# A change to a kernel

A Trainium2 kernel in raw Bass. Each change is traced through the code before it is run; then its result is given, and at the end why.

## The inputs

The reference program's inputs, by name, type and shape:

~~~text
L0_attn_x: float32 [8, 512, 128]
L0_attn_W_qkv: float32 [128, 384]
L0_attn_b_qkv: float32 [384]
L0_attn_W_out: float32 [128, 128]
L0_attn_b_out: float32 [128]
L0_ffn_gate_w: float32 [8, 128]
L0_ffn_w1: float32 [8, 512, 128]
L0_ffn_w2: float32 [8, 128, 512]
L0_ffn_w3: float32 [8, 512, 128]
L0_c: float32 [8, 128]
L0_wmod: float32 [128, 768]
~~~

## The kernel

This version passes the check below. Parts that the changes do not touch are left out, as marked.

~~~python
import concourse.bass as bass
from concourse import mybir
from contextlib import ExitStack
F32 = mybir.dt.float32
F32R = mybir.dt.float32r
BF16 = mybir.dt.bfloat16
I32, U32 = mybir.dt.int32, mybir.dt.uint32
ALU = mybir.AluOpType
ACT = mybir.ActivationFunctionType
AX = mybir.AxisListType
NB, L, D = 8, 512, 128
H, DK = 16, 8
T = NB * L
TB = L // 128
NT = T // 128
G, HG = 4, 4
E, FF = 8, 512
FB = FF // 128
NS = 2 * NT + E
SLOTS = NS * 128
EPS = 1e-5
SA, CA, GA, SB_, CB, GB = range(6)
BIG = 1e30
S_ROW = HG * DK
CONSTS, CONST_COLS = {}, 0
for _name, _cols in (("wout", D), ("gate_T", E), ("number", 128), ("before", 128), ("multiple", NT), ("partition", 1),
                     ("spare_row", NS), ("rank", NT * E)):
    CONSTS[_name] = (CONST_COLS, _cols)
    CONST_COLS += _cols
def clamp_gate(nc, dve, step, gate, sign, mag):
    step(nc.vector.tensor_scalar(sign, gate, 0.0, 2.0, ALU.is_ge, ALU.mult))
    step(nc.vector.tensor_scalar(mag, gate, -1.0, None, ALU.mult))
    step(nc.vector.tensor_tensor(mag, mag, gate, ALU.max))
    step(nc.vector.tensor_scalar(mag, mag, 0.25, None, ALU.max))
    step(nc.vector.scalar_tensor_tensor(gate, sign, -1.0, mag, ALU.add, ALU.mult))
def newton_rstd(nc, step, root, var, half):
    step(nc.vector.reciprocal(root, root))
    step(nc.vector.tensor_tensor(half, root, root, ALU.mult))
    step(nc.vector.tensor_tensor(half, half, var, ALU.mult))
    step(nc.vector.tensor_scalar(half, half, -0.5, 1.5, ALU.mult, ALU.add))
    step(nc.vector.tensor_tensor(root, root, half, ALU.mult))
def qkv_phase(nc, io, keep):
    ctx = ExitStack()
    with ctx:
        sb = lambda n, s, d=F32: ctx.enter_context(nc.sbuf_tensor("a_" + n, s, d))
        sem = lambda n: ctx.enter_context(nc.semaphore("a_" + n))
        ps = [ctx.enter_context(nc.psum_tensor(f"a_ps{i}", [128, 512], F32)) for i in range(8)]
        trans_ps, q_ps, k_ps, v_ps = ps[0:2], ps[2:4], ps[4:6], ps[6:8]
        mod, ident = keep["mod"], keep["ident"]
        csil = sb("csil", [128, NB])
        q_hi, q_lo, k_hi, k_lo = (keep[n] for n in ("q_hi", "q_lo", "k_hi", "k_lo"))
# ... lines 52 to 58 stand in the diff
        wqkv, wmod = sb("wqkv", [128, 3 * D]), sb("wmod", [128, 6 * D])
# ... lines 60 to 70 stand in the diff
        set_in, zeroed = sem("set_in"), sem("zeroed")
        one_rows = sb("one_rows", [128, 1])
        block = ctx.enter_context(nc.Block())
        @block.gpsimd
        def _(pool):
            v_aug = keep["v_aug"]
            pool.dma_start(keep["head_mask"][:], io["head_mask"]).then_inc(set_in, 16)
            pool.dma_start(one_rows[:], io["one_rows"]).then_inc(set_in, 16)
            nc.gpsimd.memset(keep["q_own"][:].bitcast(F32), 0.0)
            nc.gpsimd.memset(keep["q_pack"][:].bitcast(F32), 0.0)
            for part, value in ((slice(0, DK), 0.0), (slice(DK, 2 * DK), 1.0), (slice(2 * DK, 32), 0.0)):
                nc.gpsimd.memset(v_aug[:, :, :, :, part].rearrange("p a t j d -> p (a t j) d"), value)
            nc.gpsimd.memset(keep["k_pack"][:], 0.0).then_inc(zeroed, 1)
            pool.wait_ge(set_in, 32)
# ... lines 85 to 108 stand in the diff
                act.wait_ge(trans_done, b + 1)
                if not first:
                    act.wait_ge(v_done, b - 1)
                nc.scalar.activation(hT[:, par, :], trans_ps[par][:], ACT.Identity,
                                     bias=mod[:, SA, bass.ds(b, 1)], scale=mod[:, CA, bass.ds(b, 1)]).then_inc(hT_done, 1)
                cols = bass.ds(b * L, L)
                act.wait_ge(q_done, b + 1)
                nc.scalar.activation(q_hi[:, cols].bitcast(F32R), q_ps[par][:], ACT.Identity,
                                     bias=bias_qk[:, 0:1]).then_inc(hi_done, 1)
# ... lines 118 to 128 stand in the diff
            def step(ins):
# ... lines 130 to 185 stand in the diff
            for part in range(6):
                last = nc.tensor.matmul(ps[7][:, part * NB:(part + 1) * NB], wmod[:, part * D:(part + 1) * D],
                                        csil[:], start=True, stop=True)
            last.then_inc(mod_done, 1)
            pe.wait_ge(w_in, 64)
            pe.wait_ge(mod_copied, 1)
            def transpose_batch(b, par, first):
                pe.wait_ge(norm_done, b + 1)
                if not first:
                    pe.wait_ge(hT_done, b - 1)
                for t in range(TB):
                    last = nc.tensor.transpose(trans_ps[par][:, t * 128:(t + 1) * 128],
                                               norm[:, par, t, :], ident[:])
                last.then_inc(trans_done, 1)
            def project_batch(b, par, first):
# ... lines 201 to 206 stand in the diff
                    last = nc.tensor.matmul(v_ps[par][:, t * D:(t + 1) * D], hT[:, par, t * 128:(t + 1) * 128],
                                            wqkv[:, 2 * D:3 * D], start=True, stop=True)
                last.then_inc(v_done, 1)
            for first in (True,):
                transpose_batch(0, 0, first)
                transpose_batch(1, 1, first)
                project_batch(0, 0, first)
                project_batch(1, 1, first)
            with pe.Fori(1, NB // 2) as pair:
                for par in range(2):
                    transpose_batch(pair * 2 + par, par, False)
                for par in range(2):
                    project_batch(pair * 2 + par, par, False)
FILLS = [f for a in (0, 2) for f in (
    [(a, 3, 0)], [(a, 2, 0), (a, 0, 384)],
    [(a + 1, 3, 0)], [(a + 1, 2, 0), (a + 1, 0, 384)],
    [(a, 1, 0), (a + 1, 1, 256)])]
NF = len(FILLS)
KEY_COLS = {0: (0, 512), 1: (512, 384), 3: (896, 128)}
PAIR = 2560
SLOT_ORDER = "s0 t s1 f2 w0 f1 w1 f2 w2 w3 f2 s2 f1 s3 f2".split()
OWN_AT = (1, 3, 5, 7)
def attention_phase(nc, io, keep):
    ctx = ExitStack()
    with ctx:
        sb = lambda n, s, d=F32: ctx.enter_context(nc.sbuf_tensor("b_" + n, s, d))
        sem = lambda n: ctx.enter_context(nc.semaphore("b_" + n))
        pb = lambda n, w: ctx.enter_context(nc.psum_tensor("b_" + n, [128, w], F32))
        q_hi, q_lo, k_hi, k_lo = (keep[n] for n in ("q_hi", "q_lo", "k_hi", "k_lo"))
        q_bf, k_bf, v_all, ident = keep["q_bf"], keep["k_bf"], keep["v_all"], keep["ident"]
        q_own, q_pack, k_pack, v_aug = keep["q_own"], keep["q_pack"], keep["k_pack"], keep["v_aug"]
        head_mask, sums, den = keep["head_mask"], io["sums"], keep["den"]
        den_in, den_done, recip_out = sem("den_in"), sem("den_done"), sem("recip_out")
        k_own = sb("k_own", [128, 2, HG, L], F32R)
        probs = sb("probs", [128, 2, 2, PAIR])
        out_T = sb("out_T", [128, 2, L])
        neg_max = sb("neg_max", [HG, 2, L])
        row_max = sb("row_max", [128, 2, TB, HG])
        above_f = sb("above_f", [128, 128])
        ident_bf, above = sb("ident_bf", [128, 128], BF16), sb("above", [128, 128], BF16)
        ab_ps, c_ps, o_ps = pb("ab_ps", 2048), pb("c_ps", 512), pb("o_ps", 512)
        max_ps = [pb("max_ps0", 512), pb("max_ps1", 512)]
        const_in, const_cast, waited = sem("const_in"), sem("const_cast"), sem("waited")
        k_in = [sem(f"k_in{i}") for i in range(2)]
        q_in = [sem(f"q_in{i}") for i in range(2)]
        sums_out = [sem(f"sums_out{i}") for i in range(2)]
        q_own_done, fill_done, red_done = sem("q_own_done"), sem("fill_done"), sem("red_done")
        max_T_done, neg_done = sem("max_T_done"), sem("neg_done")
        own_pool, own_act = sem("own_pool"), sem("own_act")
        ab_done, c_done, exp_ab, exp_c = sem("ab_done"), sem("c_done"), sem("exp_ab"), sem("exp_c")
        masked, v_done, pv_done, o_copied = sem("masked"), sem("v_done"), sem("pv_done"), sem("o_copied")
        block = ctx.enter_context(nc.Block())
        U = NB * G
        PRO_FILLS = 2 * NF
        def batches(eng, slot):
            for g in range(G):
                slot(0, g, g)
            with eng.Fori(1, NB - 1) as b:
                for g in range(G):
                    slot(b, g, b * G + g)
            for g in range(G):
                slot(NB - 1, g, (NB - 1) * G + g)
        def ahead(u, n):
            return not isinstance(u, int) or u + n < U
        def first(u, n):
            return isinstance(u, int) and u < n
        def where(b, g, n):
            return b + (g + n) // G, (g + n) % G
# ... lines 275 to 283 left out
        def _(sp):
            sp.dma_start(above_f[:], io["above"]).then_inc(const_in, 16)
            def load(b, g):
                par, src, cols = g % 2, slice(S_ROW * g, S_ROW * (g + 1)), bass.ds(b * L, L)
                for slot, piece in ((1, k_hi), (2, k_lo), (3, k_hi)):
                    sp.dma_start(k_pack[S_ROW * slot:S_ROW * (slot + 1), par, :], piece[src, cols]).then_inc(k_in[par], 16)
                for slot, piece in ((1, q_hi), (2, q_hi), (3, q_lo)):
                    sp.dma_start(q_pack[S_ROW * slot:S_ROW * (slot + 1), par, :].bitcast(F32), piece[src, cols])\
# ... lines 292 to 294 left out
            def send_sums(b, g, u):
                sp.dma_start(sums[bass.ds(u * 128, 128), :], out_T[:, g % 2, :]).then_inc(sums_out[g % 2], 16)
# ... lines 297 to 323 left out
        def _(dve):
# ... lines 325 to 327 left out
            def own_head(b, g, j):
                rows = slice(S_ROW * g, S_ROW * (g + 1))
                nc.vector.tensor_scalar(q_own[rows, g, j, :], q_bf[rows, bass.ds(b * L, L)],
                                        head_mask[rows, j:j + 1], None, ALU.mult).then_inc(q_own_done, 1)
# ... lines 332 to 360 left out
        def _(pe):
            pe.wait_ge(const_cast, 2)
            def fill(bv, gv, v, f):
# ... lines 364 to 370 left out
                for j, i, c in FILLS[f]:
                    nc.tensor.matmul(bank[:, c:c + 128 * (i + 1)], q_own[:, gv, j, i * 128:(i + 1) * 128],
                                     k_bf[:, bass.ds(bv * L, 128 * (i + 1))], start=True, stop=False)
# ... lines 374 to 381 left out
            def scores(b, g, u, j):
                par, pair = g % 2, u * 2 + j // 2
# ... lines 384 to 390 left out
                for kt, (c, n) in KEY_COLS.items():
                    at = 1024 * (j % 2) + c
                    last = nc.tensor.matmul(ab_ps[:, at:at + n], k_own[:, par, j, kt * 128:(kt + 1) * 128],
                                            q_pack[:, par, L - n:L], start=True, stop=True)
                last.then_inc(ab_done, 1)
                if j % 2 == 0 and not (first(u, 1) and j == 0):
                    pe.wait_ge(exp_c, pair)
# ... lines 398 to 401 left out
            def weigh(u, par, kt):
                if kt == 0:
                    pe.wait_ge(masked, u * 10 + 10)
                    pe.wait_ge(v_done, u + 1)
                    if not first(u, 1):
                        pe.wait_ge(o_copied, u)
                for j in range(HG):
# ... lines 409 to 412 left out
                    last = nc.tensor.matmul(o_ps[32 * j:32 * j + 32, L - n:L], v_aug[:, par, kt, j, :],
# ... lines 414 to 442 left out
        def _(act):
            scale = DK ** -0.5
            def negate_max(v, par, bank):
                act.wait_ge(max_T_done, v + 1)
                nc.scalar.activation(neg_max[:, par, :].bitcast(F32R), max_ps[bank][0:HG, :], ACT.Copy,
                                     scale=-1.0).then_inc(neg_done, 1)
            def own_keys(b, g, u):
                act.wait_ge(k_in[g % 2], uses(b, g) * 48)
                for j in (2, 3):
                    nc.scalar.activation(k_own[:, g % 2, j, :], k_pack[:, g % 2, :], ACT.Copy,
                                         scale=head_mask[:, j:j + 1]).then_inc(own_act, 1)
            def augment(b, g, u):
                if not first(u, 2):
                    act.wait_ge(pv_done, u - 1)
                nc.scalar.activation(v_aug[:, g % 2, :, :, 0:DK],
                                     v_all[:, bass.ds(b * TB, TB), S_ROW * g:S_ROW * (g + 1)]
                                     .rearrange("p t (j d) -> p t j d", d=DK), ACT.Copy).then_inc(v_done, 1)
            def exps(b, g, u, pair):
                par = g % 2
                if pair == 0 and not first(u, 2):
                    act.wait_ge(pv_done, u - 1)
                for j in (0, 1):
                    act.wait_ge(ab_done, u * HG + 2 * pair + j + 1)
                    nc.scalar.activation(probs[:, par, pair, 1024 * j:1024 * (j + 1)], ab_ps[:, 1024 * j:1024 * (j + 1)],
                                         ACT.Exp, scale=scale).then_inc(exp_ab, 1)
                act.wait_ge(c_done, u * 2 + pair + 1)
                nc.scalar.activation(probs[:, par, pair, 2048:PAIR], c_ps[:], ACT.Exp, scale=scale).then_inc(exp_c, 1)
            def copy_sums(b, g, u):
# ... lines 471 to 473 left out
                nc.scalar.activation(out_T[:, g % 2, :], o_ps[:], ACT.Copy).then_inc(o_copied, 1)
# ... lines 475 to 491 left out
        def _(pool):
            def own_keys(b, g):
                pool.wait_ge(k_in[g % 2], uses(b, g) * 48)
                for j in (0, 1):
                    nc.gpsimd.tensor_tensor(k_own[:, g % 2, j, :], k_pack[:, g % 2, :],
                                            head_mask[:, j:j + 1].broadcast_to([128, L]), ALU.mult).then_inc(own_pool, 1)
# ... lines 498 to 501 left out
            def mask(b, g, u, pair):
                for j in (0, 1):
                    p = probs[:, g % 2, pair, 1024 * j:1024 * (j + 1)]
                    pool.wait_ge(exp_ab, u * HG + 2 * pair + j + 1)
# ... lines 506 to 508 left out
                pool.wait_ge(exp_c, u * 2 + pair + 1)
                pool.sem_inc(waited, 1)
                causal(probs[:, g % 2, pair, 2048:PAIR].rearrange("p (s n) -> p s n", s=2)[:, :, 0:128], 2)
# ... lines 512 to 520 left out
def route_phase(nc, io, keep):
    ctx = ExitStack()
    with ctx:
        sb = lambda n, s, d=F32: ctx.enter_context(nc.sbuf_tensor("c_" + n, s, d))
        sem = lambda n: ctx.enter_context(nc.semaphore("c_" + n))
        ps = [ctx.enter_context(nc.psum_tensor(f"c_ps{i}", [128, 512], F32)) for i in range(8)]
# ... lines 527 to 530 left out
        attn = sb("attn", [128, 2, L])
# ... lines 532 to 538 left out
        stats, mean_var = sb("stats", [128, 2, TB, 6]), sb("mean_var", [128, NT, 2])
        var, root, half = sb("var", [128, NT]), sb("root", [128, NT]), sb("half", [128, NT])
        norm, hT = sb("norm", [128, 2, TB, D]), sb("hT", [128, 2, L])
# ... lines 542 to 544 left out
        number_bf, before, ones = sb("number_bf", [128, 128], BF16), sb("before", [128, 128], BF16), sb("ones", [128, 128], BF16)
# ... lines 546 to 556 left out
        x_in = [sem(f"x_in{i}") for i in range(2)]
# ... lines 558 to 563 left out
        stats_done, aggr_done = sem("stats_done"), sem("aggr_done")
        chain, var_done, root_done = sem("dve_chain"), sem("var_done"), sem("root_done")
        h_done, trans_done = sem("h_done"), sem("trans_done")
        h_out = sem("h_out")
        hT_done, gate_done, logits_done = sem("hT_done"), sem("gate_done"), sem("logits_done")
        hi_done, lo_done = sem("hi_done"), sem("lo_done")
# ... lines 570 to 579 left out
        def weight_piece(piece):
            half_of, kind = slice(E // 2 * (piece // 4), E // 2 * (piece // 4 + 1)), piece % 4
# ... lines 582 to 584 left out
        def raw_piece(piece):
            half_of, kind = slice(E // 2 * (piece // 4), E // 2 * (piece // 4 + 1)), piece % 4
# ... lines 587 to 591 left out
        lanes = [a.bitcast(BF16).rearrange("p (t n) -> p t n", n=128)
                 for a in (flat4(norm), wout_ga[:].rearrange("p b c -> p (b c)"), ga_bias[:].rearrange("p b c -> p (b c)"), hT[:].rearrange("p a c -> p (a c)"))]
        @block.sync
        def _(sp):
            heads = sums.rearrange("(h r) n -> h r n", r=32)
            late = slice(H * EARLY, NB * H)
            def load_x(i):
                sp.dma_start(x1[:, NT // 2 * i:NT // 2 * (i + 1), :], io["x"][:, NT // 2 * i:NT // 2 * (i + 1), :]).then_inc(x_in[i], 16)
            def load_pv(b):
                sp.dma_start(pv[:, L * b:L * (b + 1)], heads[H * b:H * (b + 1), 0:DK, :]).then_inc(sums_in[b], 16)
            def load_recip(b):
                sp.dma_start(recip[:, L * b:L * (b + 1)],
                             recips[H * b:H * (b + 1), None, :].broadcast_to([H, DK, L])).then_inc(sums_in[b], 16)
# ... lines 605 to 627 left out
        def _(act):
            act.dma_start(consts[:], io["consts"]).then_inc(w_in, 16)
            act.dma_start(bias_out[:], io["bias_out"].partition_broadcast(128)).then_inc(w_in, 16)
            for part in range(3):
                act.wait_ge(parts_ps_done, part + 2)
                for i in range(2):
                    nc.scalar.activation(parts[:, part, 4 * i:4 * i + 4, :].rearrange("p b c -> p (b c)"), ps[2 + 2 * part + i][:],
                                         ACT.Copy).then_inc(parts_done, 1)
            def copy_hT(b):
                act.wait_ge(trans_done, b + 1)
                if b >= 2:
                    act.wait_ge(gate_done, b - 1)
                nc.scalar.activation(hT[:, b % 2, :], trans_ps[b % 2][:], ACT.Copy).then_inc(hT_done, 1)
            def copy_logits(b):
                act.wait_ge(gate_done, b + 1)
                nc.scalar.activation(logits[:, TB * b:TB * (b + 1), :].rearrange("p t e -> p (t e)"),
                                     gate_ps[b % 2][:, 0:TB * E], ACT.Copy).then_inc(logits_done, 1)
            def high_parts(piece):
                parts_of = weight_piece(piece)
                act.wait_ge(raw_in[piece], 16 * len(parts_of))
                for hi, lo in parts_of:
                    last = nc.scalar.activation(hi, lo.bitcast(F32), ACT.Copy)
                last.then_inc(hi_done, 1)
            def square_root(i):
                act.wait_ge(var_done, i + 1)
                nc.scalar.activation(root[:, NT // 2 * i:NT // 2 * (i + 1)], var[:, NT // 2 * i:NT // 2 * (i + 1)],
                                     ACT.Sqrt).then_inc(root_done, 1)
            square_root(0)
            for b in range(NB):
                if b == 2:
                    square_root(1)
# ... lines 659 to 666 left out
            for k in range(2):
                act.wait_ge(hot_done, k + 1)
                nc.scalar.activation(hot[k][:, :, 1, :], hot[k][:, :, 2, :], ACT.Copy, scale=partition).then_inc(by_part_done, 1)
        @block.gpsimd
        def _(pool):
# ... lines 672 to 674 left out
            def normalize_attention(b):
# ... lines 676 to 678 left out
                cols = slice(L * b, L * (b + 1))
                nc.gpsimd.tensor_tensor(attn[:, b % 2, :], pv[:, cols], recip[:, cols], ALU.mult).then_inc(attn_done, 1)
            def add_bias(b):
                pool.wait_ge(x_in[b // 4], 16)
                tiles = slice(TB * b, TB * (b + 1))
                nc.gpsimd.tensor_tensor(x1[:, tiles, :], x1[:, tiles, :],
                                        ga_bias[:, b:b + 1, :].broadcast_to([128, TB, D]), ALU.add).then_inc(biased, 1)
# ... lines 686 to 691 left out
            for piece in range(8):
                pool.wait_ge(hi_done, piece + 1)
                for hi, lo in weight_piece(piece):
                    nc.gpsimd.tensor_tensor(lo, lo.bitcast(F32), hi.bitcast(F32), ALU.subtract).then_inc(lo_done, 1)
            for k in range(2):
                pool.wait_ge(hot_done, k + 1)
                nc.gpsimd.tensor_tensor(hot[k][:, :, 0, :], hot[k][:, :, 2, :],
                                        number_bf[:, NT * k:NT * (k + 1), None].broadcast_to([128, NT, NS]),
                                        ALU.mult).then_inc(by_place_done, 1)
        @block.tensor
        def _(pe):
            for n, part in enumerate((GA, SB_, CB, GB)):
                for b in range(NB):
                    last = nc.tensor.matmul(ps[2 * n + b // 4][:, b % 4 * D:(b % 4 + 1) * D],
                                            mod[:, part, b:b + 1].broadcast_to([128, 128]), ident[:], start=True, stop=True)
# ... lines 707 to 710 left out
            def project(b, par, first):
# ... lines 712 to 714 left out
                for t in range(TB):
                    last = nc.tensor.matmul(proj_ps[par][:, t * D:(t + 1) * D], attn[:, par, t * 128:(t + 1) * 128],
                                            wout_ga[:, bass.ds(b, 1), :].rearrange("p a c -> p (a c)"),
                                            start=True, stop=True)
                last.then_inc(proj_done, 1)
            def transpose_batch(b, par, first):
# ... lines 721 to 726 left out
                last.then_inc(trans_done, 1)
# ... lines 728 to 735 left out
            def pairs(stages):
# ... lines 737 to 739 left out
                with pe.Fori(1, NB // 2) as pair:
                    for stage in stages:
                        for par in range(2):
                            stage(pair * 2 + par, par, False)
# ... lines 744 to 762 left out
        def _(dve):
            n = [0]
            def step(ins):
                n[0] += 1
                ins.then_inc(chain, 1)
                dve.wait_ge(chain, n[0])
            dve.wait_ge(w_in, W_IN)
            dve.wait_ge(parts_ps_done, 1)
            for factor, product, done in ((wout, wout_ga, wout_ga_done), (bias_out[:], ga_bias, ga_bias_done)):
                for i in range(2):
                    nc.vector.tensor_tensor(product[:, 4 * i:4 * i + 4, :], ps[i][:].rearrange("p (b c) -> p b c", c=D),
                                            factor[:, None, :].broadcast_to([128, 4, D]), ALU.mult).then_inc(done, 1)
            late = slice(H * EARLY, NB * H)
# ... lines 776 to 779 left out
            def residual(b):
                tiles = slice(TB * b, TB * (b + 1))
                dve.wait_ge(proj_done, b + 1)
                dve.wait_ge(biased, b + 1)
                nc.vector.tensor_tensor(x1[:, tiles, :], proj_ps[b % 2][:].rearrange("p (t c) -> p t c", c=D),
                                        x1[:, tiles, :], ALU.add).then_inc(x1_done, 1)
                dve.wait_ge(x1_done, b + 1)
                for t in range(TB):
                    last = nc.vector.bn_stats(stats[:, b % 2, t, :], x1[:, TB * b + t, :])
                last.then_inc(stats_done, 1)
                dve.wait_ge(stats_done, b + 1)
                for t in range(TB):
                    last = nc.vector.bn_aggr(mean_var[:, TB * b + t, :], stats[:, b % 2, t, :])
                last.then_inc(aggr_done, 1)
            def variance(i):
                half_of = slice(NT // 2 * i, NT // 2 * (i + 1))
                dve.wait_ge(aggr_done, NB // 2 * (i + 1))
                nc.vector.tensor_scalar(var[:, half_of], mean_var[:, half_of, 1], EPS, None, ALU.add).then_inc(var_done, 1)
            def inverse_root(i):
                half_of = slice(NT // 2 * i, NT // 2 * (i + 1))
                dve.wait_ge(root_done, i + 1)
                newton_rstd(nc, step, root[:, half_of], var[:, half_of], half[:, half_of])
            def second_norm(b):
                for t in range(TB):
                    at = TB * b + t
                    last = nc.vector.scalar_tensor_tensor(norm[:, b % 2, t, :], x1[:, at, :], mean_var[:, at, 0:1],
                                                          parts[:, P_CB, b, :], ALU.subtract, ALU.mult)
                step(last)
                for t in range(TB):
                    at = TB * b + t
                    last = nc.vector.scalar_tensor_tensor(h[:, at, :], norm[:, b % 2, t, :], root[:, at:at + 1],
                                                          parts[:, P_SB, b, :], ALU.mult, ALU.add)
# ... lines 812 to 816 left out
            inverse_root(0)
# ... lines 818 to 826 left out
            inverse_root(1)
# ... lines 828 to 830 left out
            wide = lambda a: a[:, :, None].broadcast_to([128, NT, E])
            tt, ts = nc.vector.tensor_tensor, nc.vector.tensor_scalar
            def first_of(hot, values, m):
                step(nc.vector.reduce_max(m, values, AX.X))
                step(tt(tmp[:], values, wide(m), ALU.is_equal))
                step(tt(tmp[:], tmp[:], rank, ALU.mult))
# ... lines 837 to 839 left out
            step(nc.vector.scalar_tensor_tensor(tmp2[:], one_hot[0][:], -3e38, logits[:], ALU.mult, ALU.add))
            first_of(one_hot[1][:], tmp2[:], top[1][:])
            chosen3 = chosen[:].rearrange("p (t e) -> p t e", e=E)
            nc.vector.tensor_tensor(chosen3, one_hot[0][:], one_hot[1][:], ALU.add).then_inc(chosen_done, 1)
            step(tt(diff[0][:], logits[:], wide(top[0]), ALU.subtract))
            nc.vector.engine_nop().then_inc(diff_done, 1)
            step(tt(diff[1][:], logits[:], wide(top[1]), ALU.subtract))
            step(ts(diff[1][:], diff[1][:], 0.0, None, ALU.min))
            nc.vector.engine_nop().then_inc(diff_done, 1)
# ... lines 849 to 852 left out
            at = 0
            for k in range(5):
                step(tt(tiles_of(1 - at, 0), tiles_of(at, 0), tiles_of(at, 1 << k), ALU.add))
                at = 1 - at
            counts = scan[at][:, PAD + NT - 1, :]
            by_tile = cmp[:, 0:E * NT].rearrange("p (e t) -> p e t", t=NT)
            step(tt(by_tile, counts[:, :, None].broadcast_to([128, E, NT]), multiple[:, None, :].broadcast_to([128, E, NT]), ALU.is_gt))
            step(nc.vector.reduce_sum(base[0][:, E:2 * E], by_tile, AX.X))
            for k in range(3):
                step(tt(base[(k + 1) % 2][:, E:2 * E], base[k % 2][:, E:2 * E], base[k % 2][:, E - (1 << k):2 * E - (1 << k)], ALU.add))
            first_tile = base[1][:, E - 1:2 * E - 1]
            place = scan[1 - at][:, PAD:PAD + NT, :]
            step(tt(place, slot_ps[:, 0:NT * E].rearrange("p (t e) -> p t e", e=E), tiles_of(at, 1), ALU.add))
            step(nc.vector.scalar_tensor_tensor(place, first_tile[:, None, :].broadcast_to([128, NT, E]), 128.0, place, ALU.mult, ALU.add))
            for k in range(2):
                step(tt(tmp[:], one_hot[k][:], place, ALU.mult))
# ... lines 869 to 874 left out
            def lane_one_hot(i):
                nc.vector.tensor_tensor(lanes[i], number_bf[:, None, :].broadcast_to([128, 16, 128]),
                                        lane_bf[:, 16 * i:16 * i + 16, None].broadcast_to([128, 16, 128]),
                                        ALU.is_equal).then_inc(lanes_done, 1)
            def tile_one_hot(k):
                nc.vector.tensor_tensor(hot[k][:, :, 2, :], number_bf[:, None, 0:NS].broadcast_to([128, NT, NS]),
                                        tile_bf[:, NT * k:NT * (k + 1), None].broadcast_to([128, NT, NS]),
# ... lines 882 to 890 left out
            step(tt(e_cmp, number[0:1, 0:NS, None].broadcast_to([1, NS, E]), first_tile[0:1, None, :].broadcast_to([1, NS, E]), ALU.is_ge))
            step(nc.vector.reduce_sum(ident_row[0:1, :], e_cmp, AX.X))
            step(ts(keep["expert_of"][:], ident_row[0:1, :], -1.0, None, ALU.add))
# ... lines 894 to 896 left out
            step(nc.vector.scalar_tensor_tensor(ident_row[:], place_no, 128.0, part_no, ALU.mult, ALU.add))
            step(ts(place_no, ident_row[:], float(T), -float(T), ALU.is_ge, ALU.mult))
            step(tt(keep["src"][:], ident_row[:], place_no, ALU.add))
            step(ts(used, used, -1.0, 1.0, ALU.mult, ALU.add))
            step(tt(used, used, spare_row[:], ALU.mult))
            step(tt(keep["dst"][:], ident_row[:], used, ALU.add))
def expert_phase(nc, io, keep, out):
    ctx = ExitStack()
    with ctx:
        sb = lambda n, s, d=F32: ctx.enter_context(nc.sbuf_tensor("d_" + n, s, d))
        sem = lambda n: ctx.enter_context(nc.semaphore("d_" + n))
        ps = [ctx.enter_context(nc.psum_tensor(f"d_ps{i}", [128, 512], F32)) for i in range(8)]
# ... lines 909 to 943 left out
        def tiles(eng, step):
            for n in range(BODY):
                step(Tile(0, n))
            with eng.Fori(1, NS // BODY - 1) as body:
# ... lines 948 to 966 left out
        def _(pool):
            def gather(i):
                nc.gpsimd.tensor_copy(src_now[:, i.place:i.place + 1], src[:, bass.ds(i.n, 1)]).then_inc(src_set, 1)
                pool.wait_ge(src_set, i.n + 1)
                pool.sem_inc(waited, 1)
                pool.indirect_dma_start(h[:, i.place, :], None, io["h_rows"],
                                        bass.IndirectOffsetOnAxis(ap=src_now[:, i.place:i.place + 1], axis=0)).then_inc(h_in[i.place], 16)
            def scatter(i):
                if i.past(RING):
                    pool.wait_ge(y_out[i.place], i.turn * 16)
                nc.gpsimd.tensor_copy(dst_now[:, i.place:i.place + 1], dst[:, bass.ds(i.n, 1)]).then_inc(dst_set, 1)
# ... lines 978 to 980 left out
                pool.indirect_dma_start(io["y_rows"], bass.IndirectOffsetOnAxis(ap=dst_now[:, i.place:i.place + 1], axis=0),
# ... lines 982 to 984 left out
            def step(i):
                if (i + RING).exists():
                    pool.wait_ge(hT_done, i.n + 1)
                    gather(i + RING)
                if (i + -3).exists():
                    scatter(i + -3)
            tiles(pool, step)
            for d in (-2, -1, 0):
                scatter(last_tile + d)
            for b in range(NB):
                pool.wait_ge(sum_done, b + 1)
                now = y_both[:, 0, TB * b:TB * (b + 1), :]
                nc.gpsimd.tensor_tensor(now, now, parts[:, P_GB, b:b + 1, :].broadcast_to([128, TB, D]), ALU.mult).then_inc(gated, 1)
        @block.tensor
        def _(pe):
# ... lines 1000 to 1004 left out
            def up(i, e):
# ... lines 1006 to 1008 left out
                weights = lambda w: w[:, bass.ds(e, 1), :].rearrange("p a n -> p (a n)")
# ... lines 1010 to 1021 left out
            def down(i, e):
# ... lines 1023 to 1025 left out
                for fb in range(FB):
                    both = w2[fb][:, bass.ds(e, 1), :].rearrange("p a n -> p (a n)")
                    high = w2[fb][:, bass.ds(e, 1), 0:D].rearrange("p a n -> p (a n)")
# ... lines 1029 to 1034 left out
            def expert(i):
                return pe.value_load(expert_of[0:1, bass.ds(i.n, 1)], min_val=0, max_val=E - 1)
            transpose_h(Tile(0, 0))
            known = {}
            def step(i):
                if i.step == 0:
                    known.clear()
                    known[0] = expert(i)
                if (i + 1).exists():
                    transpose_h(i + 1)
                up(i, known[i.step])
                if (i + -2).exists():
                    behind = known[i.step - 2] if i.step >= 2 else expert(i + -2)
                if (i + -1).exists():
                    transpose_g(i + -1)
                if i.step + 1 < BODY:
                    known[i.step + 1] = expert(i + 1)
                if (i + -2).exists():
                    down(i + -2, behind)
            tiles(pe, step)
# ... lines 1055 to 1058 left out
        def _(act):
            def high_h(i):
# ... lines 1061 to 1063 left out
                nc.scalar.activation(h_hi[:, i.par, :], hT_ps[:, 0:128], ACT.Copy).then_inc(h_hi_done, 1)
# ... lines 1065 to 1069 left out
            def high_g(i):
# ... lines 1071 to 1073 left out
                nc.scalar.activation(g_hi[:, i.par, :, :].rearrange("p a c -> p (a c)"), gT_ps[:], ACT.Copy).then_inc(g_hi_done, 1)
            def low_y(i):
# ... lines 1076 to 1078 left out
                nc.scalar.activation(y_low[:, i.par, :], y_ps[i.par][:, D:2 * D], ACT.Copy).then_inc(y_low_done, 1)
            high_h(Tile(0, 0))
            def step(i):
                if (i + 1).exists():
                    high_h(i + 1)
                gate(i)
                if (i + -1).exists():
                    high_g(i + -1)
                if (i + -2).exists():
                    low_y(i + -2)
            tiles(act, step)
# ... lines 1090 to 1093 left out
            for b in range(NB):
                if b % 2 == 0:
                    act.wait_ge(both_in[b // 2], 32)
                for t in range(TB * b, TB * (b + 1)):
                    last = nc.scalar.activation(y_both[:, 0, t, :], y_both[:, 0, t, :], ACT.Copy, scale=route_w[:, 0, t:t + 1])
                last.then_inc(first_done, 1)
        @block.vector
        def _(dve):
            def low_h(i):
# ... lines 1103 to 1105 left out
                nc.vector.tensor_tensor(h_lo[:, i.par, :], hT_ps[:, 0:128], h_hi[:, i.par, :].bitcast(F32),
                                        ALU.subtract).then_inc(h_lo_done, 1)
            def multiply(i):
# ... lines 1109 to 1112 left out
                nc.vector.tensor_tensor(g[:, i.par, :], silu[:, i.par, :], up_ps[i.par][:], ALU.mult).then_inc(g_done, 1)
            def low_g(i):
# ... lines 1115 to 1117 left out
                nc.vector.tensor_tensor(g_lo[:, i.par, :, :].rearrange("p a c -> p (a c)"), gT_ps[:],
                                        g_hi[:, i.par, :, :].rearrange("p a c -> p (a c)").bitcast(F32),
                                        ALU.subtract).then_inc(g_lo_done, 1)
            def add_y(i):
# ... lines 1122 to 1124 left out
                nc.vector.tensor_tensor(y[:, i.place, :], y_ps[i.par][:, 0:D], y_low[:, i.par, :], ALU.add).then_inc(y_done, 1)
            low_h(Tile(0, 0))
            def step(i):
                if (i + 1).exists():
                    low_h(i + 1)
                multiply(i)
                if (i + -1).exists():
                    low_g(i + -1)
                if (i + -2).exists():
                    add_y(i + -2)
            tiles(dve, step)
# ... lines 1136 to 1140 left out
            wide = lambda a: a[:, :, None].broadcast_to([128, NT, E])
            tt, ts = nc.vector.tensor_tensor, nc.vector.tensor_scalar
            n = [0]
            def step(ins):
                n[0] += 1
                ins.then_inc(chain, 1)
                dve.wait_ge(chain, n[0])
            step(nc.vector.scalar_tensor_tensor(tmp2[:], logits[:], -1.0, logits[:], ALU.mult, ALU.max))
            for i in range(2):
                step(tt(tmp[:], tmp2[:], wide(top[i]), ALU.max))
                step(nc.vector.reciprocal(tmp[:], tmp[:]))
                step(nc.vector.scalar_tensor_tensor(tmp[:], diff[i][:], -1.0, tmp[:], ALU.mult, ALU.mult))
# ... lines 1153 to 1155 left out
                step(ts(tmp[:], tmp[:], -1.0, 1.0, ALU.mult, ALU.add))
                step(tt(tmp[:], tmp[:], expd[i][:], ALU.mult))
# ... lines 1158 to 1160 left out
            def weigh(b):
                dve.wait_ge(first_done, b + 1)
                for t in range(TB * b, TB * (b + 1)):
                    last = nc.vector.scalar_tensor_tensor(y_both[:, 0, t, :], y_both[:, 1, t, :], route_w[:, 1, t:t + 1],
                                                          y_both[:, 0, t, :], ALU.mult, ALU.add)
                last.then_inc(sum_done, 1)
            def residual(b):
                dve.wait_ge(gated, b + 1)
                now = slice(TB * b, TB * (b + 1))
                nc.vector.tensor_tensor(x1[:, now, :], x1[:, now, :], y_both[:, 0, now, :], ALU.add).then_inc(out_done, 1)
# ... lines 1171 to 1175 left out
def build(nc, io, out):
    io["sums"] = nc.dram_tensor("sums", (NB * G * 128, L), F32, kind="Internal").ap()
    io["recips"] = nc.dram_tensor("recips", (NB * H, L), F32, kind="Internal").ap()
# ... lines 1179 to 1181 left out
    with ctx:
        sb = lambda n, s, d=F32: ctx.enter_context(nc.sbuf_tensor(n, s, d))
        keep = dict(mod=sb("mod", [128, 6, NB]), ident=sb("ident", [128, 128]), den=sb("den", [128, L]))
        with ExitStack() as attn:
            ab = lambda n, s, d=F32: attn.enter_context(nc.sbuf_tensor(n, s, d))
            for n in ("q_hi", "q_lo", "k_hi", "k_lo"):
                keep[n] = ab(n, [128, T])
            keep["q_bf"], keep["k_bf"] = ab("q_bf", [128, T], BF16), ab("k_bf", [128, T], BF16)
            keep["v_all"] = ab("v_all", [128, NT, D])
            keep["q_own"] = ab("q_own", [128, G, HG, L], BF16)
            keep["q_pack"] = ab("q_pack", [128, 2, L], F32R)
            keep["k_pack"] = ab("k_pack", [128, 2, L])
# ... lines 1194 to 1201 left out
        keep.update(x1=sb("x1", [128, NT, D]), parts=sb("parts", [128, 3, NB, D]),
                    w13_hi=[sb(f"w{w}_hi", [128, E, FF], F32R) for w in (1, 3)], w13_lo=[sb(f"w{w}_lo", [128, E, FF], F32R) for w in (1, 3)],
                    w2=[sb(f"w2_{fb}", [128, E, 2 * D], F32R) for fb in range(FB)],
                    src=sb("src", [128, NS], U32), dst=sb("dst", [128, NS], U32), expert_of=sb("expert_of", [1, NS], I32),
                    route_w=sb("route_w", [128, 2, NT]))
        keep.update(logits=sb("logits", [128, NT, E]), tmp=sb("tmp", [128, NT, E]), tmp2=sb("tmp2", [128, NT, E]), pick=sb("pick", [128, NT]))
# ... lines 1208 to 1213 left out
def layouts(inputs):
# ... lines 1215 to 1218 left out
    arrays = {
        "x": np.ascontiguousarray(a["L0_attn_x"]).reshape(T, D),
        "c_T": np.ascontiguousarray(a["L0_c"].T),
        "wmod": a["L0_wmod"],
        "wqkv": a["L0_attn_W_qkv"],
        "bias_qk": np.ascontiguousarray(a["L0_attn_b_qkv"][0:2 * D].reshape(2, D).T),
        "bias_v": np.ascontiguousarray(a["L0_attn_b_qkv"][2 * D:3 * D]),
# ... lines 1226 to 1246 left out
def kernel(**inputs):
# ... lines 1248 to 1252 left out
    io = {n: nc.dram_tensor("in_" + n, v.shape, mybir.dt.from_np(v.dtype), kind="ExternalInput").ap() for n, v in arrays.items()}
# ... lines 1254 to 1257 left out
    return r.results[0]["out_x"].reshape(NB, L, D)
~~~

## The check

Each version is built for the chip and then run in the instruction-level simulator with its race detector on. The run must end, and the outputs must be finite and agree with the reference within bounds. A version can fail by a data race, a semaphore race, a deadlock, NaN or inf, wrong values, a read of memory that it has not written, or a refusal by the build. The simulator fills memory that was never written with NaN and refuses most reads of bytes that still belong to an earlier tile.

## Change 1, to the kernel above

~~~diff
--- before.py
+++ after.py
@@ -52,7 +52,7 @@
         q_bf, k_bf, v_all = keep["q_bf"], keep["k_bf"], keep["v_all"]
         x = sb("x", [128, NT, D])
         norm = sb("norm", [128, 2, TB, D])
-        stats = sb("stats", [128, TB, 6])
+        stats = sb("stats", [128, 2 * TB, 6])
         mean_var = sb("mean_var", [128, NT, 2])
         var, root, half = sb("var", [128, NT]), sb("root", [128, NT]), sb("half", [128, NT])
         hT = sb("hT", [128, 2, L])
@@ -60,11 +60,12 @@
         c_T = sb("c_T", [128, NB])
         bias_qk, bias_v = sb("bias_qk", [128, 2]), sb("bias_v", [128, D])
         sign, mag = sb("sign", [128, NB]), sb("mag", [128, NB])
-        x_in = [sem(f"x_in{b}") for b in range(2)]
+        x_in = [sem(f"x_in{i}") for i in range(NB // 2)]
         w_in, c_in = sem("w_in"), sem("c_in")
         silu_done, mod_done, mod_copied = sem("silu_done"), sem("mod_done"), sem("mod_copied")
         chain = sem("dve_chain")
-        stats_done, root_done, norm_done = sem("stats_done"), sem("root_done"), sem("norm_done")
+        stats_done, var_done, root_done, norm_done = sem("stats_done"), sem("var_done"), sem("root_done"), sem("norm_done")
+        aggr_done, k_bf_done = sem("aggr_done"), sem("k_bf_done")
         trans_done, hT_done = sem("trans_done"), sem("hT_done")
         q_done, k_done, v_done = sem("q_done"), sem("k_done"), sem("v_done")
         hi_done, lo_done = sem("hi_done"), sem("lo_done")
@@ -85,24 +86,29 @@
             pool.wait_ge(zeroed, 1)
             nc.gpsimd.tensor_scalar(keep["k_pack"][:].rearrange("p a n -> p (a n)"),
                                     keep["k_pack"][:].rearrange("p a n -> p (a n)"), one_rows[:], None, ALU.add)
+            with pool.Fori(0, NB) as b:
+                pool.wait_ge(hi_done, b * 2 + 1)
+                nc.gpsimd.tensor_copy(q_bf[:, bass.ds(b * L, L)], q_hi[:, bass.ds(b * L, L)])
         @block.sync
         def _(sp):
-            sp.dma_start(c_T[:], io["c_T"]).then_inc(c_in, 16)
-            sp.dma_start(wmod[:], io["wmod"]).then_inc(c_in, 16)
-            for half_ in range(2):
-                for b in range(4 * half_, 4 * half_ + 4):
-                    sp.dma_start(x[:, TB * b:TB * b + TB, :], io["x"][:, TB * b:TB * b + TB, :]).then_inc(x_in[half_], 16)
-            sp.wait_ge(x_in[1], 64)
+            for i in range(NB // 2):
+                tiles = slice(2 * TB * i, 2 * TB * (i + 1))
+                sp.dma_start(x[:, tiles, :], io["x"][:, tiles, :]).then_inc(x_in[i], 16)
         @block.scalar
         def _(act):
+            act.dma_start(c_T[:], io["c_T"]).then_inc(c_in, 16)
+            act.dma_start(wmod[:], io["wmod"]).then_inc(c_in, 16)
             act.dma_start(wqkv[:], io["wqkv"]).then_inc(w_in, 16)
             act.dma_start(bias_qk[:], io["bias_qk"]).then_inc(w_in, 16)
             act.dma_start(bias_v[:], io["bias_v"].partition_broadcast(128)).then_inc(w_in, 16)
             act.dma_start(ident[:], io["ident"]).then_inc(w_in, 16)
             act.wait_ge(c_in, 32)
             nc.scalar.activation(csil[:], c_T[:], ACT.Silu).then_inc(silu_done, 1)
-            act.wait_ge(stats_done, 1)
-            nc.scalar.activation(root[:], var[:], ACT.Sqrt).then_inc(root_done, 1)
+            def square_root(i):
+                tiles = slice(2 * TB * i, 2 * TB * (i + 1))
+                act.wait_ge(var_done, i + 1)
+                nc.scalar.activation(root[:, tiles], var[:, tiles], ACT.Sqrt).then_inc(root_done, 1)
+            square_root(0)
             act.wait_ge(mod_copied, 1)
             act.wait_ge(w_in, 64)
             def batch(b, par, first):
@@ -118,11 +124,11 @@
                 act.wait_ge(k_done, b + 1)
                 nc.scalar.activation(k_hi[:, cols].bitcast(F32R), k_ps[par][:], ACT.Identity,
                                      bias=bias_qk[:, 1:2]).then_inc(hi_done, 1)
-            batch(0, 0, True)
-            batch(1, 1, True)
-            with act.Fori(1, NB // 2) as pair:
-                for par in range(2):
-                    batch(pair * 2 + par, par, False)
+                nc.scalar.activation(k_bf[:, cols], k_ps[par][:], ACT.Identity, bias=bias_qk[:, 1:2]).then_inc(k_bf_done, 1)
+            for b in range(NB):
+                if b % 2 == 0 and b + 2 < NB:
+                    square_root(b // 2 + 1)
+                batch(b, b % 2, b < 2)
         @block.vector
         def _(dve):
             n = [0]
@@ -130,56 +136,66 @@
                 n[0] += 1
                 ins.then_inc(chain, 1)
                 dve.wait_ge(chain, n[0])
-            for b in range(NB):
-                dve.wait_ge(x_in[b // 4], 64)
+            def statistics(i):
+                tiles = slice(2 * TB * i, 2 * TB * (i + 1))
+                dve.wait_ge(x_in[i], 16)
+                if i:
+                    dve.wait_ge(aggr_done, i)
+                for t in range(2 * TB):
+                    last = nc.vector.bn_stats(stats[:, t, :], x[:, 2 * TB * i + t, :])
+                last.then_inc(stats_done, 1)
+                dve.wait_ge(stats_done, i + 1)
+                for t in range(2 * TB):
+                    last = nc.vector.bn_aggr(mean_var[:, 2 * TB * i + t, :], stats[:, t, :])
+                last.then_inc(aggr_done, 1)
+                dve.wait_ge(aggr_done, i + 1)
+                nc.vector.tensor_scalar(var[:, tiles], mean_var[:, tiles, 1], EPS, None, ALU.add).then_inc(var_done, 1)
+            def inverse_root(i):
+                tiles = slice(2 * TB * i, 2 * TB * (i + 1))
+                dve.wait_ge(root_done, i + 1)
+                newton_rstd(nc, step, root[:, tiles], var[:, tiles], half[:, tiles])
+            def normalize(b):
+                if b >= 2:
+                    dve.wait_ge(trans_done, b - 1)
                 for t in range(TB):
-                    last = nc.vector.bn_stats(stats[:, t, :], x[:, TB * b + t, :])
-                step(last)
-                for t in range(TB):
-                    last = nc.vector.bn_aggr(mean_var[:, TB * b + t, :], stats[:, t, :])
-                step(last)
-            step(nc.vector.tensor_scalar(var[:], mean_var[:, :, 1], EPS, None, ALU.add))
-            nc.vector.engine_nop().then_inc(stats_done, 1)
+                    at = b * TB + t
+                    last = nc.vector.tensor_scalar(norm[:, b % 2, t, :], x[:, at, :], mean_var[:, at, 0:1], root[:, at:at + 1],
+                                                   ALU.subtract, ALU.mult)
+                last.then_inc(norm_done, 1)
+            def batch(b):
+                par, cols = b % 2, slice(b * L, (b + 1) * L)
+                dve.wait_ge(hi_done, 2 * b + 1)
+                nc.vector.scalar_tensor_tensor(q_lo[:, cols].bitcast(F32R), q_ps[par][:], bias_qk[:, 0:1],
+                                               q_hi[:, cols], ALU.add, ALU.subtract)
+                dve.wait_ge(hi_done, 2 * b + 2)
+                nc.vector.scalar_tensor_tensor(k_lo[:, cols].bitcast(F32R), k_ps[par][:], bias_qk[:, 1:2],
+                                               k_hi[:, cols], ALU.add, ALU.subtract)
+                dve.wait_ge(v_done, b + 1)
+                nc.vector.tensor_tensor(v_all[:, TB * b:TB * (b + 1), :],
+                                        v_ps[par][:].rearrange("p (t c) -> p t c", c=D),
+                                        bias_v[:, None, :].broadcast_to([128, TB, D]), ALU.add).then_inc(lo_done, 1)
+            statistics(0)
             dve.wait_ge(mod_done, 1)
             step(nc.vector.tensor_copy(mod[:].rearrange("p a b -> p (a b)"), ps[7][:, 0:6 * NB]))
             step(nc.vector.tensor_scalar(mod[:, CA, :], mod[:, CA, :], 1.0, None, ALU.add))
+            nc.vector.engine_nop().then_inc(mod_copied, 1)
+            inverse_root(0)
+            normalize(0)
+            normalize(1)
             step(nc.vector.tensor_scalar(mod[:, CB, :], mod[:, CB, :], 1.0, None, ALU.add))
             clamp_gate(nc, dve, step, mod[:, GA, :], sign[:], mag[:])
             clamp_gate(nc, dve, step, mod[:, GB, :], sign[:], mag[:])
-            nc.vector.engine_nop().then_inc(mod_copied, 1)
-            dve.wait_ge(root_done, 1)
-            newton_rstd(nc, step, root[:], var[:], half[:])
             dve.wait_ge(w_in, 64)
-            def normalize(b, par):
-                for t in range(TB):
-                    tile = bass.ds(b * TB + t, 1)
-                    last = nc.vector.tensor_scalar(norm[:, par, t, :], x[:, tile, :].rearrange("p a c -> p (a c)"),
-                                                   mean_var[:, tile, 0], root[:, tile], ALU.subtract, ALU.mult)
-                last.then_inc(norm_done, 1)
-            def batch(b, par):
-                cols = bass.ds(b * L, L)
-                dve.wait_ge(hi_done, 2 * b + 1)
-                nc.vector.scalar_tensor_tensor(q_lo[:, cols].bitcast(F32R), q_ps[par][:], bias_qk[:, 0:1],
-                                               q_hi[:, cols], ALU.add, ALU.subtract)
-                nc.vector.tensor_copy(q_bf[:, cols], q_hi[:, cols])
-                dve.wait_ge(hi_done, 2 * b + 2)
-                nc.vector.scalar_tensor_tensor(k_lo[:, cols].bitcast(F32R), k_ps[par][:], bias_qk[:, 1:2],
-                                               k_hi[:, cols], ALU.add, ALU.subtract)
-                nc.vector.tensor_copy(k_bf[:, cols], k_hi[:, cols])
-                dve.wait_ge(v_done, b + 1)
-                nc.vector.tensor_tensor(v_all[:, bass.ds(b * TB, TB), :],
-                                        v_ps[par][:].rearrange("p (t c) -> p t c", c=D),
-                                        bias_v[:, None, :].broadcast_to([128, TB, D]), ALU.add).then_inc(lo_done, 1)
-            for par in range(2):
-                normalize(par, par)
-            with dve.Fori(0, NB // 2 - 1) as pair:
-                for par in range(2):
-                    dve.wait_ge(trans_done, pair * 2 + par + 1)
-                    normalize(pair * 2 + 2 + par, par)
-                for par in range(2):
-                    batch(pair * 2 + par, par)
-            for par in range(2):
-                batch(NB - 2 + par, par)
+            for b in range(0, NB, 2):
+                if b + 2 < NB:
+                    statistics(b // 2 + 1)
+                batch(b)
+                if b + 2 < NB:
+                    inverse_root(b // 2 + 1)
+                    normalize(b + 2)
+                batch(b + 1)
+                if b + 2 < NB:
+                    normalize(b + 3)
         @block.tensor
         def _(pe):
             pe.wait_ge(silu_done, 1)
@@ -201,6 +217,7 @@
                 pe.wait_ge(hT_done, b + 1)
                 if not first:
                     pe.wait_ge(lo_done, b - 1)
+                    pe.wait_ge(k_bf_done, b - 1)
                 nc.tensor.matmul(q_ps[par][:], wqkv[:, 0:D], hT[:, par, :], start=True, stop=True).then_inc(q_done, 1)
                 nc.tensor.matmul(k_ps[par][:], wqkv[:, D:2 * D], hT[:, par, :], start=True, stop=True).then_inc(k_done, 1)
                 for t in range(TB):
~~~

### Trace

1. The hunks, in order.
- Hunk 1: `stats` grows from [128, 4, 6] to [128, 8, 6].
- Hunk 2: `x_in` becomes four semaphores; `var_done`, `aggr_done`, `k_bf_done` are new.
- Hunk 3: GpSimd gains a loop copying `q_hi` to `q_bf` behind `hi_done`. SP loads `x` in four DMAs of 8 tiles. `c_T` and `wmod` move to the ACT queue. `square_root(i)` covers 8 tiles per call.
- Hunk 4: ACT writes `k_bf` from `k_ps[par]` and increments `k_bf_done`; the ACT loop is unrolled.
- Hunk 5: DVE gets `statistics`, `inverse_root`, `normalize`, `batch`; the two bf16 copies leave DVE; `mod_copied` moves earlier.
- Hunk 6: `project_batch` waits on `k_bf_done >= b - 1`.

2. Loads. `x_in[i]` receives one DMA, 16 in all, and `dve.wait_ge(x_in[i], 16)` precedes `bn_stats` on tiles 8i..8i+7. For i = 3 these are 24..31, inside NT = 32. The removed `sp.wait_ge(x_in[1], 64)` is replaced by the DVE waits on all four. `c_in` totals 32; ACT waits for 32 before `Silu`, and PE reads `wmod` behind `silu_done`. `w_in` stays at 64. All of these counts agree.

3. `statistics(i)`. Does `bn_stats` overwrite `stats` under the previous `bn_aggr`? `dve.wait_ge(aggr_done, i)` closes that. `bn_aggr` sits behind `stats_done >= i + 1`, and the `var` write behind `aggr_done >= i + 1`. `square_root(i)` waits for `var_done >= i + 1`; `inverse_root(i)` for `root_done >= i + 1`. `normalize` reads `root` after the last `step` of `newton_rstd`. Calls: i = 0 up front, then 1, 2, 3 at b = 0, 2, 4 on both engines, so every tile is written before use.

4. Earlier `mod_copied`. ACT reads `mod[:, SA]` and `mod[:, CA]`; both are finished through `step` waits before the `engine_nop` increment. The later writes go to CB, GA and GB, other columns of the SBUF tensor. PE's first write to `ps[7]` as `v_ps[1]` follows `pe.wait_ge(mod_copied, 1)`, and the `tensor_copy` out of `ps[7]` was stepped before it. No overlap remains here.

5. Can the new order deadlock? DVE: statistics(0), inverse_root(0), normalize(0), normalize(1), statistics(1), batch(0), inverse_root(1), normalize(2), batch(1), normalize(3). ACT: square_root(0), square_root(1), batch(0), batch(1), square_root(2), batch(2). square_root(1) needs `var_done` 2, given by statistics(1), which itself waits, besides DVE's own semaphores, only for `x_in[1]`. PE transposes 0 and 1; project(0) needs `hT_done` 1 from ACT batch(0). ACT batch(0) gets q and k from project(0), then batch(1) gives `hT_done` 2 (`first` is true), so project(1) runs. Middle trip: transpose(2) needs `norm_done` 3, which follows DVE batch(0), and transpose(3) needs `norm_done` 4, which follows DVE batch(1) (`hi_done` 4, `v_done` 2, both available). square_root(2) needs `var_done` 3 from statistics(2), which follows normalize(3) with `trans_done >= 2`, already met. project(2) needs `lo_done` 1 and `k_bf_done` 1. Last trip: b = 6 and 7 have no statistics; project(7) needs `lo_done` 6 and `k_bf_done` 6, from batch 5 on each engine. No cycle forms.

6. GpSimd copy. `pool.wait_ge(hi_done, b * 2 + 1)`: 1 for b = 0, 7 for b = 3, 15 for b = 7, of 16 increments, all from ACT. The odd increment is the `q_hi` write of batch b. Both operands are in SBUF, so GpSimd may touch them. DVE only reads `q_hi` at the same time. The copy carries no increment; its readers are in `attention_phase`, after the end of the block, in the same position as the Pool's final `k_pack` write. What the block end waits for is not among the printed lines.

7. `k_bf` against PE. ACT reads `k_ps[par]` behind `act.wait_ge(k_done, b + 1)`. Does project(b + 2) overwrite the bank too early? It waits for `k_bf_done >= b + 1`, the increment of this very activation. For b = 0, project(2) waits for 1. That line closes the write-after-read. The output is bf16 in SBUF, which the PSUM write-dtype rule does not concern; the value is `k_ps + bias` rounded to bf16, where before it was `k_hi` rounded to bf16.

8. `k_bf` against DVE. The neighbours on ACT for b = 0, with `k_ps[0]` = `ps[4]`:
- `activation(k_hi[:, cols]..., k_ps[par][:], ...).then_inc(hi_done, 1)` brings `hi_done` to 2.
- `activation(k_bf[:, cols], k_ps[par][:], ...).then_inc(k_bf_done, 1)` comes next and reads all 128 partitions × 512 columns of `ps[4]`.

On DVE, `dve.wait_ge(hi_done, 2 * b + 2)` passes at 2 and releases `scalar_tensor_tensor(k_lo..., k_ps[par][:], bias_qk[:, 1:2], k_hi[:, cols], ...)`, which reads the same whole bank.

Does anything order the two reads? DVE's waits before the `k_lo` instruction are `hi_done` 1 and 2, plus `w_in`, `x_in` and its own semaphores. `hi_done` 2 fires before the `k_bf` activation. `k_bf_done` is waited on only in `project_batch`, by PE. ACT has no wait between `k_hi` and `k_bf`, and waits on no DVE semaphore there. So the completion of `k_hi` releases DVE's reader, and nothing makes it follow ACT's `k_bf` read.

The Trainium skill, "PSUM — Partial Sum Buffer", states that two different engines on one bank and quadrant at once raise a collision, ScalarE read with VectorE read included, and that colliding readers mostly get wrong data. Its rule is to guard by bank and quadrant, not by address. In the passing code ACT's only read of `k_ps[par]` was the `k_hi` activation, whose increment released DVE, so the two never overlapped. The added activation breaks that.

Other trips: b = 1 uses `ps[5]` with the wait at `hi_done` 4; b = 4 uses `ps[4]` at 10; b = 7 uses `ps[5]` at 16. In each case the value waited for is the `k_hi` increment, one instruction before `k_bf`. The pair is unordered in all eight batches.

9. Remaining banks. `q_ps[par]`: ACT reads once, DVE follows `hi_done >= 2b + 1`, and PE rewrites behind `lo_done`. `v_ps[par]` has DVE as its only reader, behind `v_done`. `trans_ps[par]` is rewritten behind `hT_done >= b - 1`. `norm[:, b % 2]` is rewritten behind `trans_done >= b - 1`: 1 for b = 2, 6 for b = 7. These stay ordered. SBUF grows by 96 bytes per partition, too little to sum.

10. Weighing. Counts, liveness, operand rules and first writes hold. One fault stands: ACT's new read and DVE's `k_lo` read of `k_ps[par]` share a bank with no semaphore between them, on every batch, first at b = 0 in `ps[4]`. Both are reads, so the outcome rests on the detector treating a read against a read on one bank as a conflict; the skill counts it as one. If it did not, the version would likely pass. The forecast is a data race, reported as a PSUM bank conflict between ACT and DVE.

Verdict before the run: it fails with a data race (chance of passing: 14 in 100).

### Result

The version failed with a data race.

~~~text
PsumBankConflict: PSUM bank conflict (core 0): DVE READ(a_ps4) and the earlier Activation READ(a_ps4) both use PSUM bank 4, partitions 0-31, and nothing orders them: the earlier instruction is Activation instruction #13 and engine DVE is only synchronized with Activation instructions through #12.
Prior Instruction I-114 : ACT Activation out=[dt.bfloat16@k_bf_set:[[4096, 128], [1, 512]]] in=[dt.float32@a_ps4_set:[[512, 128], [1, 512]], dt.float32@a_bias_qk_set+1:[[2, 128], [1, 1]], 1, 0] func=ActivationFunctionType.Identity  update:S[a_k_bf_done]++1
Current Instruction I-268 : DVE TensorScalarPtr wait:S[a_hi_done]>=2 out=[dt.float32r@k_lo_set:[[4096, 128], [1, 512]]] in=[dt.float32@a_ps4_set:[[512, 128], [1, 512]], dt.float32@a_bias_qk_set+1:[[2, 128], [1, 1]], dt.float32@k_hi_set:[[4096, 128], [1, 512]]] op0=AluOpType.add reverse0=False op1=AluOpType.subtract reverse1=False apply_transpose=False is_tensor_scalar_addr=False is_scalar_tensor_tensor=True is_tensor_tensor_scan=False negate_second_output=False 
~~~

## Trying a fix

Step 8 found this fault. a_ps4 is k_ps[0]; Activation instruction #13, I-114, is the k_bf read, while I-268, the k_lo read, waits only for a_hi_done >= 2, which reaches #12, the k_hi write. DVE must also wait for k_bf_done.

~~~diff
--- before.py
+++ after.py
@@ -169,4 +169,5 @@
                                                q_hi[:, cols], ALU.add, ALU.subtract)
                 dve.wait_ge(hi_done, 2 * b + 2)
+                dve.wait_ge(k_bf_done, b + 1)
                 nc.vector.scalar_tensor_tensor(k_lo[:, cols].bitcast(F32R), k_ps[par][:], bias_qk[:, 1:2],
                                                k_hi[:, cols], ALU.add, ALU.subtract)
~~~

The count b + 1 is the increment of the batch's own k_bf activation, so the k_lo read starts after it in all eight batches. That activation follows k_hi on ACT with no wait between, so no new cycle forms. PE still waits for lo_done before it rewrites the bank. No storage is added. The remaining risk is a later fault that the first message hid, such as one around the Pool copy at the block's end. Chance of passing: 88 in 100.

The patched version passed the check.

The pass confirms that the `k_bf_done` wait removes the reported conflict, and the check found no second failure behind it; the patched version was not run on a chip. It cures the fault and gives up only the overlap of the two bank reads. "DVE must also wait for k_bf_done" is too strong: issuing the `k_bf` activation before `k_hi` would order them too, by the increment on `k_hi`. PE's own `k_bf_done` wait is now covered by `lo_done`.

## Why change 1 failed

The deciding rule comes from the Trainium skill, "PSUM — Partial Sum Buffer": two engines must not access one bank and quadrant at once, read against read included. Before the change, `k_hi` was ACT's only read of the bank, and its increment ordered DVE behind it. The fault could show on a chip too (not run): the same page reports a collision error and mostly wrong data for colliding readers.

The trace in hindsight. Step 8 decided it. One statement there is false: its list of DVE's waits before the `k_lo` instruction leaves out `mod_done` and `root_done`. At b = 0 the `root_done` value waited for comes from `square_root(0)`, an ACT instruction before `k_hi`, so the finding stands. Step 9's 96 bytes (4 × 6 × 4) recount correctly. Step 6 left open what the block end waits for, which is not printed; the patched version passed with the GpSimd copy unchanged. The first result settles step 10's doubt: the detector counts read against read on one bank.

To carry over. When a change adds a ScalarE or VectorE read of a PSUM bank that the other engine also reads, check that the reads are ordered, in either direction: where a semaphore orders them directly, the engine that reads second waits for an increment on the last read it has to follow, or on a later compute instruction or drain of the engine that reads first, not an earlier one. Two reads of one bank and quadrant by different engines collide like a read and a write.
